# A change to a kernel

A Trainium2 kernel in Tile for eight cores. Each change is traced through the code before it is run; then its result is given, and at the end why.

## The inputs

From the reference program:

~~~python
kernel_name = 'mk_decoder_postln_d1_seqx_r8_92580d'
~~~

The reference program's inputs, by name, type and shape, before any split over the cores:

~~~text
x: bfloat16 [32, 56, 128]
ctx_1024: bfloat16 [32, 1500, 128]
L0_attn_w_qkv: bfloat16 [128, 384]
L0_attn_proj_matrix: bfloat16 [16, 8, 32]
L0_attn_w_out: bfloat16 [128, 128]
L0_attn_b_out: bfloat16 [128]
L0_xattn_Wq: bfloat16 [128, 128]
L0_xattn_bq: bfloat16 [128]
L0_xattn_Wk: bfloat16 [128, 128]
L0_xattn_bk: bfloat16 [128]
L0_xattn_Wv: bfloat16 [128, 128]
L0_xattn_bv: bfloat16 [128]
L0_xattn_Wo: bfloat16 [128, 128]
L0_xattn_bo: bfloat16 [128]
L0_ffn_W1: bfloat16 [128, 512]
L0_ffn_b1: bfloat16 [512]
L0_ffn_quantum_phases: bfloat16 [512]
L0_ffn_quantum_weights_real: bfloat16 [512]
L0_ffn_quantum_weights_imag: bfloat16 [512]
L0_ffn_W2: bfloat16 [512, 128]
L0_ffn_b2: bfloat16 [128]
~~~

## The kernel

This version passes the check below.

~~~python
import contextlib
import numpy as np
import ml_dtypes
import concourse.bass as bass
from concourse import mybir
BF = mybir.dt.bfloat16
F32 = mybir.dt.float32
ACT = mybir.ActivationFunctionType
ALU = mybir.AluOpType
ENG = mybir.EngineType
NQ = 56
NB = 4
KC = 125
NC = 12
EPS = 1e-5
MAGIC = 12582912.0
TWO_PI = float(2.0 * np.pi)
SCALE = float(1.0 / np.sqrt(8.0))
def input_shard_spec():
    core = ("core_a", "core_b", "hbm")
    return {"x": (core, None, None), "ctx_1024": (core, None, None)}
def _constants():
    p = np.arange(128)[:, None]
    ident = np.eye(128)
    kvmask = (p // 32 == (np.arange(32)[None] // 8)).astype(np.float32)
    pmask = (p // 8 == np.arange(16)[None]).astype(np.float32)
    eps = np.float32(1e-8)
    parts = []
    for _ in range(3):
        h = np.float32(ml_dtypes.bfloat16(eps))
        parts.append(h)
        eps = np.float32(eps - h)
    zep = np.zeros((128, 32))
    zep[0:3] = np.array(parts)[:, None]
    return np.concatenate([ident, kvmask, pmask, zep], 1).astype(ml_dtypes.bfloat16)
def _selections():
    m = np.arange(64)
    sel = np.zeros((128, 4, 64))
    for s in range(2):
        mine = m[m // 8 % 2 == s]
        sel[32 * (mine // 16) + mine % 16, s, mine] = 1
        sel[32 * (mine // 16) + 16 + mine % 16, 2 + s, mine] = 1
    return sel.reshape(128, 256).astype(ml_dtypes.bfloat16)
def kernel(tc, ins, outs):
    nc = tc.nc
    out = outs[0]
    x, ctx = ins["x"], ins["ctx_1024"]
    ca = nc.inline_tensor(_constants(), name="masks")
    cb = nc.inline_tensor(_selections(), name="selections")
    with contextlib.ExitStack() as es:
        one = es.enter_context(tc.tile_pool(name="one", bufs=1))
        wk = es.enter_context(tc.tile_pool(name="wk", bufs=3))
        pp = es.enter_context(tc.tile_pool(name="pp", bufs=5))
        ps_o = es.enter_context(tc.tile_pool(name="ps_o", bufs=1, space=bass.MemoryType.PSUM))
        ps_m = es.enter_context(tc.tile_pool(name="ps_m", bufs=3, space=bass.MemoryType.PSUM))
        head = es.enter_context(contextlib.ExitStack())
        ps_h = head.enter_context(tc.tile_pool(name="ps_h", bufs=4, space=bass.MemoryType.PSUM))
        es.enter_context(tc.manual_schedule(engines={ENG.PE, ENG.Activation, ENG.DVE, ENG.Pool, ENG.SP}))
        tiles = []
        def mtile(shape, dtype, tag, name):
            tiles.append(name)
            return ps_m.tile(shape, dtype, tag=tag, name=name)
        def mm(o, l, r, start=True, stop=True, **kw):
            return nc.tensor.matmul(o, l, r, start=start, stop=stop, skip_group_check=True, **kw)
        def mmc(o, l, r, start=True, stop=True):
            m = l.shape[-1]
            for j in range(0, m, 32):
                e = min(j + 32, m)
                mm(o[j:e], l[:, j:e], r, start, stop)
        def vcopy(o, i):
            return nc.vector.tensor_copy(out=o, in_=i)
        def acopy(o, i):
            return nc.scalar.copy(out=o, in_=i)
        def flat(t):
            return t.rearrange("p a b -> p (a b)")
        xt = one.tile([128, 2, 128], BF, name="xt")
        nc.vector.memset(xt[:], 0.0)
        xv = x.rearrange("(a b) n d -> b n a d", b=2)
        csa = one.tile([128, 208], BF, name="csa")
        ident, kvmask, pmask = csa[:, 0:128], csa[:, 128:160], csa[:, 160:176]
        zep = csa[:, 176:208]
        wqkv = one.tile([128, 384], BF, name="wqkv")
        proj = one.tile([128, 32], BF, name="proj")
        wraw = one.tile([128, 4, 128], BF, name="wraw")
        wkraw = wraw[:, 3, :]
        wout = one.tile([128, 128], BF, name="wout")
        w1 = one.tile([128, 512], BF, name="w1")
        w2 = one.tile([128, 4, 128], BF, name="w2")
        rows = one.tile([32, 128], BF, name="rows")
        brow = one.tile([128, 3, 128], BF, name="brow")
        b1row = one.tile([128, 512], BF, name="b1row")
        nc.vector.memset(rows[:], 0.0)
        nc.vector.memset(brow[:], 0.0)
        KEY = [0, 0, 0, 4]
        cT = [one.tile([128, 1504], BF, name=f"cT{b}") for b in range(NB)]
        wT = one.tile([128, 2, 128], BF, name="wT")
        wvT, woT = (wT[:, i, :] for i in range(2))
        wkh = one.tile([128, 16, 128], BF, name="wkh")
        wqk = one.tile([128, 16, 128], BF, name="wqk")
        bqb = one.tile([128, NQ], BF, name="bqb")
        cq = one.tile([128, 16], F32, name="cq")
        vv = [one.tile([128, NC, 8, 32], BF, name=f"vv{b}") for b in range(NB)]
        va = [one.tile([128, 4, 64], BF, name=f"va{b}") for b in range(NB)]
        def rows_of(b):
            return slice(64 * (b % 2), 64 * (b % 2) + NQ)
        crows = ctx.rearrange("b k d -> (b k) d")
        def load_ctx(b, lo, hi):
            r = 1500 * b - KEY[b]
            nc.sync.dma_start_transpose(out=cT[b][:, lo:hi], in_=crows[r + lo:r + hi])
        def load_w(e, i, n):
            e.dma_start(out=wraw[:, i, :], in_=ins["L0_xattn_" + n][:, :])
        nc.scalar.preload_act_table_set("natural_log_exp_and_others")
        nc.sync.dma_start(out=csa[:], in_=ca[:, :])
        nc.sync.dma_start(out=xt[0:NQ], in_=xv[0])
        nc.sync.dma_start(out=xt[64:64 + NQ], in_=xv[1])
        nc.gpsimd.dma_start(out=proj[:], in_=ins["L0_attn_proj_matrix"].rearrange("h d f -> (h d) f"))
        nc.sync.dma_start(out=wqkv[:], in_=ins["L0_attn_w_qkv"][:, :])
        load_w(nc.gpsimd, 3, "Wk")
        load_w(nc.gpsimd, 0, "Wv")
        load_w(nc.gpsimd, 1, "Wq")
        nc.gpsimd.dma_start(out=brow[0:1, 0, :], in_=ins["L0_attn_b_out"][None, :])
        nc.gpsimd.dma_start(out=rows[0:1, :], in_=ins["L0_xattn_bq"][None, :])
        load_ctx(0, 0, 752)
        load_ctx(0, 752, 1504)
        nc.sync.dma_start(out=wout[:], in_=ins["L0_attn_w_out"][:, :])
        nc.sync.dma_start(out=rows[1:2, :], in_=ins["L0_xattn_bv"][None, :])
        for i, n in enumerate(("quantum_phases", "quantum_weights_real", "quantum_weights_imag")):
            nc.sync.dma_start(out=rows[4 + 4 * i:8 + 4 * i, :], in_=ins["L0_ffn_" + n].rearrange("(c p) -> c p", p=128))
        load_ctx(1, 0, 1504)
        load_w(nc.sync, 2, "Wo")
        load_ctx(2, 0, 1504)
        load_ctx(3, 0, 1504)
        nc.sync.dma_start(out=brow[0:1, 1, :], in_=ins["L0_xattn_bo"][None, :])
        nc.sync.dma_start(out=brow[0:1, 2, :], in_=ins["L0_ffn_b2"][None, :])
        for g in range(4):
            hs = slice(4 * g, 4 * g + 4)
            nc.gpsimd.tensor_tensor(out=wkh[:, hs], in0=wkraw.unsqueeze(1).broadcast_to([128, 4, 128]),
                                    in1=pmask[:, hs].unsqueeze(2).broadcast_to([128, 4, 128]), op=ALU.mult)
        for b in range(4):
            nc.gpsimd.memset(vv[b][:, :, :, 16:32], 1.0)
        for b in (2, 3):
            nc.gpsimd.memset(va[b][:], 0.0)
            nc.gpsimd.memset(va[b][rows_of(b), :, 32:64], 1.0)
        nc.gpsimd.memset(b1row[:], 0.0)
        mhalf = one.tile([128, 1], F32, name="mhalf")
        nc.vector.memset(mhalf[:], -0.5)
        epsc = one.tile([128, 1], F32, name="epsc")
        nc.vector.memset(epsc[:], EPS)
        ones = one.tile([128, 128], BF, name="ones")
        nc.vector.memset(ones[:], 1.0)
        for b in range(2):
            nc.vector.memset(va[b][:], 0.0)
            nc.vector.memset(va[b][rows_of(b), :, 32:64], 1.0)
        x1b = one.tile([128, 2, 128], BF, name="x1b")
        x2b = one.tile([128, 2, 128], BF, name="x2b")
        x2T = one.tile([128, 2, 128], BF, name="x2T")
        frac = one.tile([128, 2, 4, 128], F32, name="frac")
        ob = one.tile([128, 2, 128], BF, name="ob")
        mine = one.tile([128, 2, 128], BF, name="mine")
        last = one.tile([64, 128], BF, name="last")
        got = one.tile([128, 8, 128], BF, name="got")
        got2 = one.tile([64, 8, 128], BF, name="got2")
        hello = one.tile([128, 8, 2], BF, name="hello")
        gotl = one.tile([64, 8, 128], BF, name="gotl")
        nc.vector.memset(x1b[:], 0.0)
        pbd = one.tile([128, 16, 32], BF, name="pbd")
        vecs = one.tile([128, 32], F32, name="vecs")
        qbd = [one.tile([128, 16, NQ], BF, name=f"qbd{b}") for b in range(NB)]
        ste = [one.tile([128, 9], F32, name=f"ste{i}") for i in range(4)]
        def stats_eps(r, sl, st):
            mv = wk.tile([128, 2], F32, tag="mv", name="mve")
            nc.vector.bn_stats(out=st[sl, 0:6], in_=r)
            nc.vector.bn_aggr(out=mv[sl], in_=st[sl])
            return mv
        def rstd_eps(mv, sl):
            rs = wk.tile([128, 1], F32, tag="rs", name="rse")
            nc.gpsimd.tensor_tensor(out=rs[sl], in0=mv[sl, 1:2], in1=mhalf[sl], op=ALU.pow)
            return rs
        def rstd_of(mv, sl, on_act, name):
            rs = wk.tile([128, 1], F32, tag="rs", name="rs" + name)
            if on_act:
                nc.scalar.activation(out=rs[sl], in_=mv[sl, 1:2], func=ACT.Ln, bias=epsc[sl])
                nc.scalar.activation(out=rs[sl], in_=rs[sl], func=ACT.Exp, scale=-0.5)
            else:
                nc.gpsimd.tensor_scalar(out=rs[sl], in0=mv[sl, 1:2], scalar1=EPS, scalar2=None, op0=ALU.add)
                nc.gpsimd.tensor_tensor(out=rs[sl], in0=rs[sl], in1=mhalf[sl], op=ALU.pow)
            return rs
        def stats(r, sl, name):
            st = wk.tile([128, 6], F32, tag="st", name="st" + name)
            mv = wk.tile([128, 2], F32, tag="mv", name="mv" + name)
            nc.vector.bn_stats(out=st[sl], in_=r)
            nc.vector.bn_aggr(out=mv[sl], in_=st[sl])
            return mv
        def normed(o, py, sl, mv, rs):
            return nc.vector.tensor_scalar(out=o, in0=py, scalar1=mv[sl, 0:1], scalar2=rs[sl], op0=ALU.subtract, op1=ALU.mult)
        def transpose(o, i, col):
            k, m = i.shape[0], i.shape[-1]
            idn = ident[0:k, 0:k] if k == 128 or i.base_partition() == 0 else ident[64:64 + k, 64:64 + k]
            if not col:
                return nc.tensor.transpose(o, i, idn)
            for j in range(0, m, 32):
                e = min(j + 32, m)
                nc.tensor.transpose(o[j:e], i[:, j:e], idn)
        def query(b, first, tile, tag):
            pg = []
            if first:
                for u in range(2):
                    pg.append(tile([128, 8, NQ], F32, tag=tag, name="pg"))
                    for h in range(8):
                        mm(pg[u][:, h, :], wkh[:, 8 * u + h, :], bqb[:], h == 0, False)
            x1T = yield
            for u in range(2):
                hs = slice(8 * u, 8 * u + 8)
                if first:
                    for h in range(8):
                        mm(pg[u][:, h, :], wqk[:, 8 * u + h, :], x1T, False, True)
                    (acopy if u else vcopy)(qbd[b][:, hs], pg[u][:])
                else:
                    p = tile([128, 8, NQ], F32, tag=tag, name="pg")
                    for h in range(8):
                        mmc(p[:, h, :], wqk[:, 8 * u + h, :], x1T)
                    nc.vector.tensor_tensor(out=qbd[b][:, hs], in0=p[:], in1=cq[:, hs].unsqueeze(2).broadcast_to([128, 8, NQ]),
                                            op=ALU.add)
                yield
        qf = [one.tile([128, 4, 128], BF, name=f"qf{a}") for a in range(2)]
        kfs = [None, None]
        def features(a, first):
            t_ = (lambda o, i: nc.tensor.transpose(o, i, ident)) if first else (lambda o, i: transpose(o, i, True))
            m_ = mm if first else mmc
            tile, tag = (ps_h.tile, "h") if first else (mtile, "m")
            px = tile([128, 128], BF, tag=tag, name="px")
            t_(px[:], xt[:, a, :])
            xT = wk.tile([128, 128], BF, tag="xT", name="xT")
            vcopy(xT[:], px[:])
            yield 70, 150, 0
            pq = tile([128, 2, 128], F32, tag=tag, name="pq")
            m_(pq[:, 0, :], wqkv[:, 128:256], xT[:])
            m_(pq[:, 1, :], wqkv[:, 0:128], xT[:])
            pv = tile([128, 128], F32, tag=tag, name="pv")
            m_(pv[:], xT[:], wqkv[:, 256:384])
            kqT = wk.tile([128, 2, 128], BF, tag="kqT", name="kqT")
            cp = acopy if first else vcopy
            cp(kqT[:], pq[:])
            for b in (2 * a, 2 * a + 1):
                s = rows_of(b)
                cp(va[b][s, :, 0:32], pv[s].rearrange("p (c j) -> p c j", c=4))
            yield 200, 750, 0
            ke = wk.tile([128, 512], BF, tag="ke", name="ke")
            kr = wk.tile([128, 512], BF, tag="kr", name="kr")
            qe = wk.tile([128, 4, 128], BF, tag="qe", name="qe")
            if first:
                pk = [ps_h.tile([128, 256], F32, tag="h", name="pk") for i in range(2)]
                for i in range(2):
                    mm(pk[i][:], kqT[:, 0, :], flat(pbd[:, 8 * i:8 * i + 8, :]))
            else:
                pk = tile([128, 512], F32, tag=tag, name="pk")
                m_(pk[:], kqT[:, 0, :], flat(pbd[:]))
                nc.scalar.activation(out=ke[:], in_=pk[:], func=ACT.Exp)
                yield 260, 0, 1500
                nc.vector.tensor_scalar(out=ke[:], in0=ke[:], scalar1=1.0, scalar2=None, op0=ALU.min)
                nc.vector.scalar_tensor_tensor(out=kr[:], in0=pk[:], scalar=1.0, in1=ke[:], op0=ALU.add, op1=ALU.max)
            pf = tile([128, 4, 128], F32, tag=tag, name="pf")
            for c in range(4):
                m_(pf[:, c, :], flat(pbd[:, 4 * c:4 * c + 4, :]), kqT[:, 1, :])
            if first:
                for i in range(2):
                    ci, cj = slice(256 * i, 256 * i + 256), slice(256 - 256 * i, 512 - 256 * i)
                    nc.scalar.activation(out=ke[:, ci], in_=pk[i][:], func=ACT.Exp)
                    nc.vector.tensor_scalar(out=kr[:, cj], in0=pk[1 - i][:], scalar1=0.0, scalar2=None, op0=ALU.max)
                nc.vector.tensor_scalar(out=ke[:], in0=ke[:], scalar1=1.0, scalar2=None, op0=ALU.min)
            nc.scalar.activation(out=qe[:], in_=pf[:], func=ACT.Exp)
            kfs[a] = (ke, kr) if first else (kr,)
            yield 270, 950, 600
            nc.vector.tensor_scalar(out=qe[:], in0=qe[:], scalar1=1.0, scalar2=None, op0=ALU.min)
            for w in ((slice(0, 64), slice(64, 128)) if first else (slice(0, 128),)):
                nc.vector.scalar_tensor_tensor(out=qf[a][:, :, w], in0=pf[:, :, w], scalar=1.0, in1=qe[:, :, w],
                                               op0=ALU.add, op1=ALU.max)
                yield 0, 950, 0
        def attend(b, first):
            a, h, sl = b // 2, 64 * (b % 2), rows_of(b)
            w = sl
            tile, tag = (ps_h.tile, "h") if first else (mtile, "m")
            m_ = mm if first else mmc
            pkv = tile([128, 8, 32], F32, tag=tag, name="pkv")
            for c in range(4):
                for i, f in enumerate(kfs[a]):
                    m_(flat(pkv[:, 2 * c:2 * c + 2, :]), f[:, 128 * c:128 * c + 128], va[b][:, c, :],
                       i == 0 and (not first or c == 0), i == len(kfs[a]) - 1)
            km = wk.tile([128, 8, 32], BF, tag="kvm", name="kvm")
            nc.vector.tensor_tensor(out=km[:], in0=pkv[:], in1=kvmask.unsqueeze(1).broadcast_to([128, 8, 32]),
                                    op=ALU.mult)
            yield 140, 340, 0
            pa = tile([128, 2, NQ], F32, tag=tag, name="pa")
            for c in range(4):
                mm(pa[32 * c:32 * c + 32, 1, :], zep, ones[:, 0:NQ], True, False)
            for t in (1, 0):
                for c in range(4):
                    mm(pa[32 * c:32 * c + 32, t, :], km[:, 2 * c + t, :], qf[a][:, c, w], False, True)
            zr = wk.tile([128, NQ], F32, tag="zr", name="zr")
            nc.vector.reciprocal(out=zr[:], in_=pa[:, 1, :])
            aT = wk.tile([128, NQ], BF, tag="aT", name="aT")
            nc.vector.tensor_tensor(out=aT[:], in0=pa[:, 0, :], in1=zr[:], op=ALU.mult)
            if first:
                py = tile([128, 128], F32, tag=tag, name="py")
                m_(py[sl], ones[:, 0:NQ], brow[:, 0, :], True, False)
                m_(py[sl], ident[:, sl], xt[:, a, :], False, False)
            yield 110, 680, 0
            if not first:
                py = tile([128, 128], F32, tag=tag, name="py")
                m_(py[sl], ones[:, 0:NQ], brow[:, 0, :], True, False)
                m_(py[sl], ident[:, sl], xt[:, a, :], False, False)
            m_(py[sl], aT[:], wout[:], False, True)
            mv = stats(py[sl], sl, "a")
            rs = rstd_of(mv, sl, first, "a")
            if not first:
                yield 210, 400, 850
            normed(x1b[sl, a, :], py[sl], sl, mv, rs)
            yield 0, 320, 0
            q = query(b, first, tile, tag)
            next(q)
            if first:
                yield
            pt = tile([128, 128], BF, tag=tag, name="pt")
            if first:
                nc.tensor.transpose(pt[:, sl], x1b[sl, a, :], ident[sl, sl])
            else:
                transpose(pt[:], x1b[:, a, :], True)
            x1T = wk.tile([128, NQ], BF, tag="x1T", name="x1T")
            vcopy(x1T[:], pt[:, sl])
            yield 70, 100, 0
            q.send(x1T[:])
            if not first:
                yield
            next(q)
            yield
        def keys(b, c):
            return cT[b][:, KEY[b] + KC * c:KEY[b] + KC * c + KC]
        def values(b, first):
            for g in range(3):
                p = mtile([128, 4, 128], F32, tag="m", name="pvv")
                for c in range(4):
                    (mm if first else mmc)(p[:KC, c, :], keys(b, 4 * g + c), wvT)
                (acopy if first else vcopy)(vv[b][:KC, 4 * g:4 * g + 4, :, 0:16],
                                            p[:KC].rearrange("k c (g d) -> k c g d", d=16))
                yield 270, 600, 0
        turnb = one.tile([128, 4, NQ], F32, name="turnb")
        recs = one.tile([128, 48 + NQ], F32, name="recs")
        nc.gpsimd.memset(recs[:], 1.0)
        def after(b, po):
            a, h, sl = b // 2, 64 * (b % 2), rows_of(b)
            oc = wk.tile([128, 4, NQ], BF, tag="oc", name="oc")
            vcopy(flat(oc[:]), po[:])
            yield 0, 350, 0
            pot = mtile([128, 4, 4, 32], BF, tag="m", name="pot")
            for i in range(4):
                transpose(pot[sl, 2 * (i % 2) + i // 2].rearrange("p a b -> p (a b)"), oc[:, i, :], True)
            rec = recs[:, 16 * b:16 * b + 16].rearrange("p (a b) -> p a b", a=4)
            nc.vector.reciprocal(out=rec[sl], in_=pot[sl, :, :, 16])
            o5 = ob[sl, a, :].rearrange("p (r j s d) -> p r j s d", r=2, j=4, s=2)
            for s in range(2):
                nc.vector.tensor_tensor(out=o5[:, :, :, s, :], in0=pot[sl, 2 * s:2 * s + 2, :, 8 * s:8 * s + 8],
                                        in1=rec[sl, 2 * s:2 * s + 2].unsqueeze(3).broadcast_to([NQ, 2, 4, 8]), op=ALU.mult)
            yield 270, 700, 0
            pt = mtile([128, 128], BF, tag="m", name="pto")
            transpose(pt[:], ob[:, a, :], True)
            oT = wk.tile([128, NQ], BF, tag="oT", name="oT")
            nc.vector.tensor_scalar(out=oT[:], in0=pt[:, sl], scalar1=vecs[:, 1:2], scalar2=None, op0=ALU.add)
            yield 70, 200, 0
            py = mtile([128, 128], F32, tag="m", name="pyx")
            m_ = mmc
            m_(py[sl], ones[:, 0:NQ], brow[:, 1, :], True, False)
            m_(py[sl], ident[:, sl], x1b[:, a, :], False, False)
            m_(py[sl], oT[:], woT, False, True)
            mv = stats(py[sl], sl, "b")
            rs = rstd_of(mv, sl, False, "b")
            yield 210, 400, 850
            normed(x2b[sl, a, :], py[sl], sl, mv, rs)
            yield 0, 320, 0
            pt = mtile([128, 128], BF, tag="m", name="ptx")
            transpose(pt[:], x2b[:, a, :], True)
            vcopy(x2T[:, a, sl], pt[:, sl])
            yield 70, 100, 0
            ph = mtile([128, 4, NQ], F32, tag="m", name="ph")
            for c in range(4):
                cs = slice(128 * c, 128 * c + 128)
                m_(ph[:, c, :], w1[:, cs], x2T[:, a, sl], True, True)
            t = wk.tile([128, 4, NQ], F32, tag="t", name="t")
            n = wk.tile([128, 4, NQ], F32, tag="n", name="n")
            e = nc.gpsimd
            nc.vector.scalar_tensor_tensor(out=t[:], in0=ph[:], scalar=0.1 / TWO_PI, in1=turnb[:], op0=ALU.mult, op1=ALU.add)
            e.tensor_scalar(out=n[:], in0=t[:], scalar1=MAGIC, scalar2=MAGIC, op0=ALU.add, op1=ALU.subtract)
            e.tensor_tensor(out=frac[:, a, :, sl], in0=t[:], in1=n[:], op=ALU.subtract)
            yield 260, 350, 0
        def after_last(b, po):
            a, sl = b // 2, rows_of(b)
            oc = wk.tile([128, 2, 2, NQ], BF, tag="oc", name="oc")
            pv = po.rearrange("p (r s n) -> p r s n", r=2, s=2)
            vcopy(oc[:, 0], pv[:, 0])
            acopy(oc[:, 1], pv[:, 1])
            py = ps_t.tile([128, 128], F32, tag="t", name="pyx")
            mm(py[sl], ones[:, 0:NQ], brow[:, 1, :], True, False)
            mm(py[sl], bvb[:], woT, False, False)
            mm(py[sl], ident[:, sl], x1b[:, a, :], False, False)
            yield
            pn = mtile([128, 2, NQ], F32, tag="m", name="pn")
            for t in (1, 0):
                for r in range(2):
                    for k in range(2):
                        mm(pn[64 * r:64 * r + 64, t, :], sel[:, 2 * t + k, :], oc[:, r, k, :], t == 1 and k == 0, True)
            rec = recs[:, 48:48 + NQ]
            nc.vector.reciprocal(out=rec, in_=pn[:, 1, :])
            oT = wk.tile([128, NQ], BF, tag="oT", name="oT")
            nc.vector.tensor_tensor(out=oT[:], in0=pn[:, 0, :], in1=rec, op=ALU.mult)
            yield
            mm(py[sl], oT[:], woT, False, True)
            nc.vector.bn_stats(out=ste[3][sl, 0:6], in_=py[sl])
            yield
            mv = wk.tile([128, 2], F32, tag="mv", name="mvx")
            nc.vector.bn_aggr(out=mv[sl], in_=ste[3][sl])
            rs = rstd_eps(mv, sl)
            yield
            normed(x2b[sl, a, :], py[sl], sl, mv, rs)
            yield
            ph = mtile([128, 4, NQ], F32, tag="m", name="ph")
            for i in range(2):
                mm(ph[:], ident, turns[:, i, :].unsqueeze(2).broadcast_to([128, 4, NQ]), i == 0, False)
            pt = mtile([128, 128], BF, tag="m", name="ptx")
            nc.tensor.transpose(pt[:, sl], x2b[sl, a, :], ident[sl, sl])
            vcopy(x2T[:, a, sl], pt[:, sl])
            yield
            for c in range(4):
                mm(ph[:, c, :], w1s[:, 128 * c:128 * c + 128], x2T[:, a, sl], False, True)
            yield
            n = wk.tile([128, 4, NQ], F32, tag="n", name="n")
            hs = [slice(0, 2), slice(2, 4)]
            for h in hs:
                nc.vector.tensor_scalar(out=n[:, h], in0=ph[:, h], scalar1=MAGIC, scalar2=MAGIC, op0=ALU.add, op1=ALU.subtract)
            for h in hs:
                nc.vector.tensor_tensor(out=frac[:, a, h, sl], in0=ph[:, h], in1=n[:, h], op=ALU.subtract)
            yield
        fl = one.tile([1, 1], mybir.dt.int32, name="fl")
        def count():
            n = 48 + NQ
            cl = one.tile([128, n], F32, name="cl")
            good = one.tile([128, n], BF, name="good")
            nc.vector.tensor_scalar(out=cl[:], in0=recs[:], scalar1=1e25, scalar2=1e-25, op0=ALU.min, op1=ALU.max)
            yield
            nc.vector.tensor_tensor(out=good[:], in0=cl[:], in1=recs[:], op=ALU.is_equal)
            yield
            pc = mtile([128, n], F32, tag="m", name="pc")
            mm(pc[0:1, :], ones[:, 0:1], good[:])
            yield
            nc.vector.tensor_reduce(out=fl[:], in_=pc[0:1, :], axis=mybir.AxisListType.X, op=ALU.min)
            yield
        pbm = one.tile([128, 896], BF, name="pbm")
        ocm = one.tile([128, 4, NQ], BF, name="ocm")
        mx = one.tile([112, 8, 3], F32, name="mx")
        mxs = one.tile([112, 8], F32, name="mxs")
        mxb = one.tile([112, 16], BF, name="mxb")
        hsel = one.tile([16, 8], BF, name="hsel")
        recm = one.tile([128, 4, 4], F32, name="recm")
        neg = one.tile([16, KC], BF, name="neg")
        bd = one.tile([16, 8, 112], BF, name="bd")
        oTm = one.tile([128, NQ], BF, name="oTm")
        stm = one.tile([128, 6], F32, name="stm")
        mvm = one.tile([128, 2], F32, name="mvm")
        rsm = one.tile([128, 1], F32, name="rsm")
        tm, nm = (one.tile([128, 4, NQ], F32, name=n) for n in ("tm", "nm"))
        def with_max():
            p0, p1, p2 = ps = [mtile([128, 512], F32, tag="m", name="pmx") for _ in range(3)]
            v, s, p, order = nc.vector, nc.scalar, nc.tensor, tc.alloc_semaphore("order")
            X = mybir.AxisListType.X
            used = [p0, p1, p2, pbm, ocm, mx, mxs, mxb, hsel, neg, bd, oTm, stm, mvm, rsm, tm, nm, csa, wT, w1, vecs, recm, ones,
                    brow, turnb, epsc, x1b, x2b, x2T, ob, frac] + qbd + cT + vv
            stages = []
            def on(e, *work):
                stages.append((e, work))
            def rowmax(b, h):
                on(p, *[lambda g=g: mm(ps[g][:112, 0:500], flat(qbd[b][:, 2 * h:2 * h + 2]),
                                       cT[b][:, KEY[b] + 500 * g:KEY[b] + 500 * g + 500]) for g in range(3)])
                on(v, *[lambda g=g: v.tensor_reduce(out=mx[:, h, g:g + 1], in_=ps[g][:112, 0:500], axis=X, op=ALU.max)
                        for g in range(3)])
            def chunk_scores(b, c):
                for u in range(2):
                    mm(ps[u][:KC, 0:448], keys(b, c), flat(qbd[b][:, 8 * u:8 * u + 8]), True, False)
                    i = mm(ps[u][:KC, 0:448], neg[:], flat(bd[:, 4 * u:4 * u + 4]), False, True)
                return i
            def chunk(b, c):
                on(p, lambda: chunk_scores(b, c))
                on(s, *[lambda u=u: s.activation(out=pbm[:KC, 448 * u:448 * u + 448], in_=ps[u][:KC, 0:448], func=ACT.Exp, scale=SCALE)
                        for u in range(2)])
                on(p, lambda: products_av(b, c, p2, pbm))
            def row(b):
                a, sl = b // 2, rows_of(b)
                for h in range(8):
                    rowmax(b, h)
                on(v, lambda: v.tensor_reduce(out=mxs[:], in_=mx[:], axis=X, op=ALU.max))
                on(v, lambda: vcopy(mxb[:, 0:8], mxs[:]))
                on(v, lambda: v.tensor_tensor(out=mxs[:], in0=mxs[:], in1=mxb[:, 0:8], op=ALU.subtract))
                on(v, lambda: vcopy(mxb[:, 8:16], mxs[:]))
                on(p, lambda: mm(p0[0:16, 0:112], mxb[:], ident[0:112, 0:112]))
                on(v, lambda: v.tensor_tensor(out=bd[:], in0=p0[0:16, 0:112].unsqueeze(1).broadcast_to([16, 8, 112]),
                                              in1=hsel.unsqueeze(2).broadcast_to([16, 8, 112]), op=ALU.mult))
                for c in range(NC):
                    chunk(b, c)
                on(v, lambda: vcopy(flat(ocm[:]), p2[:, 0:224]))
                pot = p0[:].rearrange("p (k j d) -> p k j d", k=4, j=4)
                at = [128 * (2 * (i % 2) + i // 2) for i in range(4)]
                on(p, *[lambda i=i: mm(p0[sl, at[i]:at[i] + 128], ocm[:, i, :], ident) for i in range(4)])
                on(v, lambda: v.reciprocal(out=recm[sl], in_=pot[sl, :, :, 16]))
                o5 = ob[sl, a, :].rearrange("p (r j s d) -> p r j s d", r=2, j=4, s=2)
                on(v, *[lambda i=i: v.tensor_tensor(out=o5[:, :, :, i, :], in0=pot[sl, 2 * i:2 * i + 2, :, 8 * i:8 * i + 8],
                                                    in1=recm[sl, 2 * i:2 * i + 2].unsqueeze(3).broadcast_to([NQ, 2, 4, 8]),
                                                    op=ALU.mult) for i in range(2)])
                on(p, lambda: mm(p1[:, 0:NQ], ob[sl, a, :], ident[sl, sl]))
                on(v, lambda: v.tensor_scalar(out=oTm[:], in0=p1[:, 0:NQ], scalar1=vecs[:, 1:2], scalar2=None, op0=ALU.add))
                on(p, lambda: mm(p0[sl, 0:128], ones[:, 0:NQ], brow[:, 1, :], True, False),
                   lambda: mm(p0[sl, 0:128], ident[:, sl], x1b[:, a, :], False, False),
                   lambda: mm(p0[sl, 0:128], oTm[:], woT, False, True))
                on(v, lambda: v.bn_stats(out=stm[sl], in_=p0[sl, 0:128]))
                on(v, lambda: v.bn_aggr(out=mvm[sl], in_=stm[sl]))
                on(s, lambda: s.activation(out=rsm[sl], in_=mvm[sl, 1:2], func=ACT.Ln, bias=epsc[sl]))
                on(s, lambda: s.activation(out=rsm[sl], in_=rsm[sl], func=ACT.Exp, scale=-0.5))
                on(v, lambda: normed(x2b[sl, a, :], p0[sl, 0:128], sl, mvm, rsm))
                on(p, lambda: mm(p1[:, 0:NQ], x2b[sl, a, :], ident[sl, sl]))
                on(v, lambda: vcopy(x2T[:, a, sl], p1[:, 0:NQ]))
                ph = p0[:, 0:4 * NQ].rearrange("p (c n) -> p c n", c=4)
                for c in range(4):
                    cs = slice(128 * c, 128 * c + 128)
                    on(p, lambda c=c, cs=cs: mm(ph[:, c, :], w1[:, cs], x2T[:, a, sl], True, True))
                on(v, lambda: v.scalar_tensor_tensor(out=tm[:], in0=ph, scalar=0.1 / TWO_PI, in1=turnb[:], op0=ALU.mult, op1=ALU.add))
                on(v, lambda: v.tensor_scalar(out=nm[:], in0=tm[:], scalar1=MAGIC, scalar2=MAGIC, op0=ALU.add, op1=ALU.subtract))
                on(v, lambda: v.tensor_tensor(out=frac[:, a, :, sl], in0=tm[:], in1=nm[:], op=ALU.subtract))
            on(v, lambda: v.memset(neg[:], -1.0))
            on(v, lambda: v.tensor_tensor(out=hsel[:], in0=ident[0:16, 0:8], in1=ident[0:16, 8:16], op=ALU.add))
            for b in range(NB):
                row(b)
            with tc.tile_critical(name="with_max", done={(order, len(stages)): used}):
                for k, (e, work) in enumerate(stages):
                    if k:
                        e.wait_ge(order, k)
                    for w in work:
                        i = w()
                    i.then_inc(order, 1)
        turn = one.tile([128, 4], F32, name="turn")
        tmp = one.tile([128, 4], F32, name="tmp")
        sc = one.tile([128, 2, 4], F32, name="sc")
        wrs, wis = (one.tile([128, 4], F32, name=n) for n in ("wrs", "wis"))
        turns = one.tile([128, 2, 4], BF, name="turns")
        b1c = one.tile([128, 4], F32, name="b1c")
        sel = one.tile([128, 4, 64], BF, name="sel")
        w1s = one.tile([128, 512], BF, name="w1s")
        bvb = one.tile([128, NQ], BF, name="bvb")
        def phases():
            p = nc.gpsimd
            p.tensor_scalar(out=turn[:], in0=vecs[:, 4:8], scalar1=1.0 / TWO_PI, scalar2=None, op0=ALU.mult)
            p.tensor_scalar(out=tmp[:], in0=turn[:], scalar1=MAGIC, scalar2=MAGIC, op0=ALU.add, op1=ALU.subtract)
            p.tensor_tensor(out=sc[:, 0, :], in0=turn[:], in1=tmp[:], op=ALU.subtract)
            p.tensor_scalar(out=sc[:, 1, :], in0=sc[:, 0, :], scalar1=0.25, scalar2=None, op0=ALU.add)
            p.tensor_scalar(out=tmp[:], in0=sc[:, 1, :], scalar1=MAGIC, scalar2=MAGIC, op0=ALU.add, op1=ALU.subtract)
            p.tensor_tensor(out=sc[:, 1, :], in0=sc[:, 1, :], in1=tmp[:], op=ALU.subtract)
            p.tensor_scalar(out=tmp[:], in0=vecs[:, 12:16], scalar1=0.1, scalar2=None, op0=ALU.mult)
            p.tensor_tensor(out=wrs[:], in0=vecs[:, 8:12], in1=tmp[:], op=ALU.mult)
            p.tensor_tensor(out=wis[:], in0=vecs[:, 12:16], in1=tmp[:], op=ALU.mult)
        def biased():
            pb1 = mtile([128, 4], F32, tag="m", name="pb1")
            for c in range(4):
                mmc(pb1[:, c:c + 1], b1row[:, 128 * c:128 * c + 128], ones[:, 0:1])
            vcopy(b1c[:], pb1[:])
            nc.vector.tensor_scalar(out=w1s[:], in0=w1[:], scalar1=0.1 / TWO_PI, scalar2=None, op0=ALU.mult)
            vcopy(bvb[:], vecs[:, 1:2].broadcast_to([128, NQ]))
            p = nc.gpsimd
            p.tensor_scalar(out=b1c[:], in0=b1c[:], scalar1=0.1 / TWO_PI, scalar2=None, op0=ALU.mult)
            p.tensor_tensor(out=turn[:], in0=sc[:, 0, :], in1=b1c[:], op=ALU.add)
            p.tensor_copy(out=turnb[:], in_=turn[:].unsqueeze(2).broadcast_to([128, 4, NQ]))
            p.tensor_copy(out=turns[:, 0, :], in_=turn[:])
            p.tensor_tensor(out=turn[:], in0=turn[:], in1=turns[:, 0, :], op=ALU.subtract)
            p.tensor_copy(out=turns[:, 1, :], in_=turn[:])
            yield
        def load_vecs():
            pv = mtile([128, 32], BF, tag="m", name="pvec")
            nc.tensor.transpose(pv[:], rows[:], ident[0:32, 0:32])
            vcopy(vecs[:], pv[:])
        junk = ps_o.tile([128, 224], F32, tag="o", name="junk")
        def warm(n):
            for _ in range(n):
                mm(junk[:, 0:64], ones[:], ones[:, 0:64])
        def products(g):
            p = ps_h.tile([128, 4, 128], F32, tag="h", name="pqk")
            mm(flat(p[:]), wraw[:, 1, :], flat(wkh[:, 4 * g:4 * g + 4]))
            acopy(wqk[:, 4 * g:4 * g + 4], p[:])
        f0, s0, s1 = features(0, True), attend(0, True), attend(1, False)
        v0 = values(0, True)
        warm(40)
        next(f0)
        for i in range(2):
            hs = slice(8 * i, 8 * i + 8)
            nc.vector.tensor_tensor(
                out=pbd[:, hs], in0=proj[:].unsqueeze(1).broadcast_to([128, 8, 32]),
                in1=pmask[:, hs].unsqueeze(2).broadcast_to([128, 8, 32]), op=ALU.mult)
        warm(9)
        next(f0)
        warm(9)
        next(f0)
        pw = mtile([128, 128], BF, tag="m", name="pw")
        nc.tensor.transpose(pw[:], wraw[:, 0, :], ident)
        acopy(wvT, pw[:])
        products(0)
        products(1)
        next(f0)
        next(s0)
        next(f0)
        products(2)
        next(s0)
        products(3)
        next(v0)
        load_vecs()
        vcopy(bqb[:], vecs[:, 0:1].broadcast_to([128, NQ]))
        next(s0)
        next(s0)
        next(v0)
        next(v0)
        warm(12)
        next(s0)
        warm(8)
        next(s0)
        pw = mtile([128, 128], BF, tag="m", name="pwo")
        nc.tensor.transpose(pw[:], wraw[:, 2, :], ident)
        vcopy(woT, pw[:])
        pw = mtile([128, 16], F32, tag="m", name="pcq")
        for h in range(16):
            mm(pw[:, h:h + 1], wkh[:, h, :], bqb[:, 0:1])
        vcopy(cq[:], pw[:])
        phases()
        head.close()
        main = es.enter_context(contextlib.ExitStack())
        ps_s = main.enter_context(tc.tile_pool(name="ps_s", bufs=2, space=bass.MemoryType.PSUM, reuse_waits="tile"))
        AV_, S_, E_ = 120, 460, 800
        FEATURES = [(70, 150, 0, 1), (200, 750, 0, 2), (260, 0, 0, 1, 478), (270, 800, 0, 1, 478), (0, 820, 0, 0)]
        ATTEND = [(140, 340, 0, 1), (110, 680, 0, 1), (210, 400, 900, 1), (0, 320, 0, 0), (70, 100, 0, 1),
                  (230, 540, 0, 1), (230, 540, 0, 1)]
        VALUES = [(270, 600, 0, 1)] * 3
        AFTER = [(0, 350, 0, 0), (270, 700, 0, 1), (70, 200, 0, 1), (210, 400, 900, 1), (0, 320, 0, 0), (70, 100, 0, 1),
                 (130, 320, 0, 1)]
        side = []
        clock = {"pe": 0, "dve": 0, "act": 0, "start": 0}
        free = [0, 0, 0]
        FAR = 10 ** 9
        def add(g, costs, dls, ready=0):
            side.append({"g": g, "c": list(costs), "d": list(dls), "t": ready, "held": []})
        def begin(e):
            t = max(clock["pe"], e["t"])
            n = e["c"][0][3]
            return max(t, sorted(free)[n - 1]) if n else t
        def part(e):
            t = begin(e)
            p, d, late, n = e["c"][0][:4]
            act = e["c"][0][4] if len(e["c"][0]) > 4 else 0
            next(e["g"], None)
            e["c"].pop(0)
            e["d"].pop(0)
            if p:
                clock["pe"] = t + p
            done = t + p
            if d:
                done = clock["dve"] = max(clock["dve"], t + (p + 190 if p else 0)) + d
            for k in e["held"]:
                free[k] = done
            e["held"] = []
            if act:
                done = clock["act"] = max(clock["act"], t + p + 190) + act
            for _ in range(n):
                k = min(range(3), key=lambda j: free[j])
                free[k] = FAR if late or act else done
                if late or act:
                    e["held"].append(k)
            e["t"] = done + 150 + late
            if not e["c"]:
                next(e["g"], None)
                side.remove(e)
        def step():
            clock["start"] = max(clock["act"], clock["pe"] + 190)
            clock["act"] = clock["start"] + E_
            clock["pe"] += AV_
            while True:
                end = max(clock["act"], clock["start"] + E_) - 190 - S_ + 40
                able = [e for e in side if begin(e) + e["c"][0][0] <= end]
                if not able:
                    break
                part(min(able, key=lambda e: e["d"][0]))
        def scores(prev):
            clock["pe"] = max(clock["pe"], prev + 60) + S_
        def finish(i):
            while True:
                due = [e for e in side if e["d"][0] <= i]
                if not due:
                    break
                part(min(due, key=lambda e: begin(e)))
        def by(last, n, gap=1.0):
            return [last - gap * (n - 1 - i) for i in range(n)]
        def both(f, *more):
            yield from f
            for m in more:
                add(*m, clock["dve"])
        def clears():
            for t in (ob, x2b):
                nc.vector.memset(t[:], 0.0)
            yield
            for h in (NQ, 64 + NQ):
                nc.vector.memset(x2T[:, :, h:h + 8], 0.0)
                nc.vector.memset(frac[:, :, :, h:h + 8], 0.0)
            yield
            for t in (mine, last):
                nc.vector.memset(t[:], 0.0)
            for t in ste:
                nc.vector.memset(t[:, 6:8], 0.0)
                nc.vector.memset(t[:, 8:9], 128 * EPS)
            yield
        nc.sync.dma_start(out=b1row[0:1, :], in_=ins["L0_ffn_b1"][None, :])
        nc.sync.dma_start(out=w1[:], in_=ins["L0_ffn_W1"][:, :])
        nc.sync.dma_start(out=w2[:], in_=ins["L0_ffn_W2"].rearrange("(c p) d -> p c d", p=128))
        nc.sync.dma_start(out=flat(sel[:]), in_=cb[:, :])
        add(s1, ATTEND, by(11, 7))
        add(biased(), [(20, 500, 0, 1)], (21,), 12000)
        add(values(1, False), VALUES, (13, 17, 21))
        add(clears(), [(0, 300, 0, 0)] * 3, (11, 12, 20))
        add(both(features(1, False), (attend(2, False), ATTEND, by(22, 7, 1.3)), (attend(3, False), ATTEND, by(34, 7, 1.5))),
            FEATURES, by(12, 5))
        add(values(2, False), VALUES, (25, 29, 33))
        add(values(3, False), VALUES, (37, 41, 45))
        pend = []
        cur = [None]
        def products_av(b, c, po, pt_):
            for r in range(2):
                for j in range(4):
                    g = 4 * r + j
                    i = mm(po[32 * j:32 * j + 32, 112 * r:112 * r + 112], vv[b][:KC, c, g, :], pt_[:KC, 112 * g:112 * g + 112],
                       c == 0 and r == 0, c == NC - 1)
            return i
        def flush():
            b, c, pt_ = pend.pop(0)
            if c == 0:
                cur[0] = ps_o.tile([128, 224], F32, tag="o", name=f"po{b}")
            po = cur[0]
            products_av(b, c, po, pt_)
            if c == NC - 1 and b < NB - 1:
                g = after(b, po)
                add(g, AFTER, by(12 * b + 26, 7, 1.5), clock["pe"] + 190)
        for b in range(NB):
            for c in range(NC):
                finish(12 * b + c)
                s = ps_s.tile([128, 2, 512], F32, tag="s", name="s")
                pb = pp.tile([128, 896], BF, tag="p", name="p")
                for u in range(2):
                    mmc(s[:KC, u, 0:448], keys(b, c), flat(qbd[b][:, 8 * u:8 * u + 8]))
                scores(clock["start"])
                nc.scalar.activation(out=pb[:KC].rearrange("p (u k) -> p u k", u=2), in_=s[:KC, :, 0:448],
                                     func=ACT.Exp, scale=SCALE)
                pend.append((b, c, pb))
                if len(pend) > 2:
                    flush()
                step()
        finish(1000)
        while pend:
            flush()
        main.close()
        cc = es.enter_context(tc.collective(replica_groups=[list(range(8))], shared_outs=[got[:], got2[:], gotl[:], hello[:]], sems=4))
        ps_t = es.enter_context(tc.tile_pool(name="ps_t", bufs=4, space=bass.MemoryType.PSUM, reuse_waits="tile"))
        sn = one.tile([128, 2, 4], F32, name="sn")
        av = one.tile([128, 4], F32, name="av")
        dA = one.tile([128, 4, 128], BF, name="dA")
        sb = one.tile([128, 2, 4, 128], BF, name="sb")
        def sines(a, w, c=slice(0, 4)):
            nc.scalar.activation(out=sb[:, a, c, w], in_=frac[:, a, c, w], func=ACT.Sin, scale=TWO_PI)
        def ffn(a, w, o, st, tile, tag, parts):
            n = w.stop - w.start
            sl = slice(0, n)
            pz = ps_t.tile([128, 4, n], F32, tag="t", name="pz")
            for c in range(4):
                cs = slice(128 * c, 128 * c + 128)
                mm(pz[:, c, :], b1row[:, cs], ones[:, 0:n], c == 0, False)
                mm(pz[:, c, :], w1[:, cs], x2T[:, a, w], False, False)
            yield
            ab = wk.tile([128, 4, 128], BF, tag="ab", name="ab")
            for c in range(4):
                mm(pz[:, c, :], dA[:, c, :], sb[:, a, c, w], False, True)
            for c in parts:
                nc.scalar.activation(out=ab[:, c, 0:n], in_=pz[:, c], func=ACT.Relu)
            yield
            py = tile([128, 128], F32, tag=tag, name="pyf")
            mm(py[sl], ones[:, 0:n], brow[:, 2, :], True, False)
            mm(py[sl], ident[:, w], x2b[:, a, :], False, False)
            yield
            for c in range(4):
                mm(py[sl], ab[:, c, 0:n], w2[:, c, :], False, c == 3)
            yield
            mv = stats_eps(py[sl], sl, st)
            rs = rstd_eps(mv, sl)
            yield
            normed(o, py[sl], sl, mv, rs)
            yield
        def broadcast(k, o, i):
            return cc.remote_dma_broadcast_einops(o, i, remote_sem=cc.sems[k], repeat="R p f -> S p R f")
        ov = out.rearrange("(r a b) n d -> b a n r d", a=2, b=2)
        def store(b, i):
            nc.sync.dma_start(out=ov[b % 2, b // 2], in_=i)
        w0, w2_, w3 = slice(0, 128), slice(0, 64), slice(64, 128)
        whole, halves = [slice(0, 4)], [slice(0, 2), slice(2, 4)]
        send = [lambda: broadcast(3, hello[:], ones[:, 0:2]), lambda: broadcast(0, got[:], mine[:, 0, :]),
                lambda: broadcast(1, got2[:], mine[0:64, 1, :]), lambda: broadcast(2, gotl[:], last[:])]
        def forwards():
            return (ffn(0, w0, mine[:, 0, :], ste[0], mtile, "m", halves), ffn(1, w2_, mine[0:64, 1, :], ste[1], ps_t.tile, "t", whole),
                    ffn(1, w3, last[:], ste[2], mtile, "m", halves))
        def amplitude(c):
            return nc.vector.tensor_scalar(out=dA[:, c, :], in0=ident, scalar1=av[:, c:c + 1], scalar2=None, op0=ALU.mult)
        g3, (f0, f2, f3), cn = after_last(3, cur[0]), forwards(), count()
        next(g3)
        nc.scalar.activation(out=sn[:], in_=sc[:], func=ACT.Sin, scale=TWO_PI)
        sines(0, w0)
        sines(1, w2_)
        next(g3)
        next(f0)
        next(cn)
        nc.vector.tensor_tensor(out=av[:], in0=sn[:, 1, :], in1=wrs[:], op=ALU.mult)
        nc.vector.tensor_tensor(out=tmp[:], in0=sn[:, 0, :], in1=wis[:], op=ALU.mult)
        next(cn)
        nc.vector.tensor_tensor(out=av[:], in0=av[:], in1=tmp[:], op=ALU.add)
        next(g3)
        next(f2)
        amplitude(0)
        next(g3)
        for c in range(1, 4):
            amplitude(c)
        next(cn)
        next(f0)
        next(f2)
        next(cn)
        next(g3)
        rv = nc.values_load(fl[0:1, 0:1], min_val=0, max_val=128)
        with tc.If(rv < 128, preferred_fallthrough_block=False) as bad:
            nc.scalar.preload_act_table_set("natural_log_exp_and_others")
            with_max()
            nc.scalar.preload_act_table_set("trig_and_small")
            sines(0, w0)
            sines(1, slice(0, 128))
            incs = [send[0]()]
            for k, g in enumerate(forwards()):
                for _ in g:
                    pass
                incs.append(send[k + 1]())
        with bad.Else():
            send[0]()
            next(f0)
            next(g3)
            next(f0)
            next(g3)
            next(f0)
            next(f2)
            next(f2)
            next(g3)
            for c in halves:
                sines(1, w3, c)
            next(f3)
            next(f0)
            send[1]()
            next(f2)
            next(f3)
            next(f3)
            next(f2)
            send[2]()
            for _ in f3:
                pass
            send[3]()
        cc.wait_inc(cc.sems[3], incs[0], acquire=[hello[:]])
        cc.wait_inc(cc.sems[0], incs[1], acquire=[got[:]])
        for b in range(2):
            store(b, got[rows_of(b)])
        cc.wait_inc(cc.sems[1], incs[2], acquire=[got2[:]])
        store(2, got2[0:NQ])
        cc.wait_inc(cc.sems[2], incs[3], acquire=[gotl[:]])
        store(3, gotl[0:NQ])
~~~

## The check

Each version is built for the chip and then run in the instruction-level simulator with its race detector on. The run must end, and the outputs must be finite and agree with the reference within bounds. A version can fail by a data race, a semaphore race, a deadlock, NaN or inf, wrong values, a read of memory that it has not written, or a refusal by the build. The simulator fills memory that was never written with NaN and refuses most reads of bytes that still belong to an earlier tile. Tile gives a tile its slot at its first write; tiles of one tag take their slots in the order in which the code first writes them, while other ready work may be reordered; a deadlock over slots is found when the kernel is built.

## Change 1, to the kernel above

~~~diff
--- before.py
+++ after.py
@@ -393,24 +393,24 @@
             yield 260, 350, 0
         def after_last(b, po):
             a, sl = b // 2, rows_of(b)
-            oc = wk.tile([128, 2, 2, NQ], BF, tag="oc", name="oc")
+            oc = [wk.tile([128, 2, NQ], BF, tag=f"oc{r}", name=f"oc{r}") for r in range(2)]
             pv = po.rearrange("p (r s n) -> p r s n", r=2, s=2)
-            vcopy(oc[:, 0], pv[:, 0])
-            acopy(oc[:, 1], pv[:, 1])
+            vcopy(oc[0][:], pv[:, 0])
+            acopy(oc[1][:], pv[:, 1])
             py = ps_t.tile([128, 128], F32, tag="t", name="pyx")
             mm(py[sl], ones[:, 0:NQ], brow[:, 1, :], True, False)
             mm(py[sl], bvb[:], woT, False, False)
             mm(py[sl], ident[:, sl], x1b[:, a, :], False, False)
             yield
-            pn = mtile([128, 2, NQ], F32, tag="m", name="pn")
+            pn = [mtile([128, NQ], F32, tag="m", name=f"pn{t}") for t in range(2)]
             for t in (1, 0):
                 for r in range(2):
                     for k in range(2):
-                        mm(pn[64 * r:64 * r + 64, t, :], sel[:, 2 * t + k, :], oc[:, r, k, :], t == 1 and k == 0, True)
+                        mm(pn[t][64 * r:64 * r + 64], sel[:, 2 * t + k, :], oc[r][:, k, :], k == 0, k == 1)
             rec = recs[:, 48:48 + NQ]
-            nc.vector.reciprocal(out=rec, in_=pn[:, 1, :])
+            nc.vector.reciprocal(out=rec, in_=pn[1][:])
             oT = wk.tile([128, NQ], BF, tag="oT", name="oT")
-            nc.vector.tensor_tensor(out=oT[:], in0=pn[:, 0, :], in1=rec, op=ALU.mult)
+            nc.vector.tensor_tensor(out=oT[:], in0=pn[0][:], in1=rec, op=ALU.mult)
             yield
             mm(py[sl], oT[:], woT, False, True)
             nc.vector.bn_stats(out=ste[3][sl, 0:6], in_=py[sl])
@@ -419,11 +419,12 @@
             nc.vector.bn_aggr(out=mv[sl], in_=ste[3][sl])
             rs = rstd_eps(mv, sl)
             yield
-            normed(x2b[sl, a, :], py[sl], sl, mv, rs)
-            yield
             ph = mtile([128, 4, NQ], F32, tag="m", name="ph")
             for i in range(2):
                 mm(ph[:], ident, turns[:, i, :].unsqueeze(2).broadcast_to([128, 4, NQ]), i == 0, False)
+            yield
+            normed(x2b[sl, a, :], py[sl], sl, mv, rs)
+            yield
             pt = mtile([128, 128], BF, tag="m", name="ptx")
             nc.tensor.transpose(pt[:, sl], x2b[sl, a, :], ident[sl, sl])
             vcopy(x2T[:, a, sl], pt[:, sl])
@@ -467,7 +468,7 @@
         rsm = one.tile([128, 1], F32, name="rsm")
         tm, nm = (one.tile([128, 4, NQ], F32, name=n) for n in ("tm", "nm"))
         def with_max():
-            p0, p1, p2 = ps = [mtile([128, 512], F32, tag="m", name="pmx") for _ in range(3)]
+            p0, p1, p2 = ps = [ps_t.tile([128, 512], F32, tag="t", name="pmx") for _ in range(3)]
             v, s, p, order = nc.vector, nc.scalar, nc.tensor, tc.alloc_semaphore("order")
             X = mybir.AxisListType.X
             used = [p0, p1, p2, pbm, ocm, mx, mxs, mxb, hsel, neg, bd, oTm, stm, mvm, rsm, tm, nm, csa, wT, w1, vecs, recm, ones,
@@ -793,7 +794,8 @@
             yield
             for c in range(4):
                 mm(py[sl], ab[:, c, 0:n], w2[:, c, :], False, c == 3)
-            yield
+                if c % 2:
+                    yield
             mv = stats_eps(py[sl], sl, st)
             rs = rstd_eps(mv, sl)
             yield
@@ -808,30 +810,35 @@
         whole, halves = [slice(0, 4)], [slice(0, 2), slice(2, 4)]
         send = [lambda: broadcast(3, hello[:], ones[:, 0:2]), lambda: broadcast(0, got[:], mine[:, 0, :]),
                 lambda: broadcast(1, got2[:], mine[0:64, 1, :]), lambda: broadcast(2, gotl[:], last[:])]
-        def forwards():
-            return (ffn(0, w0, mine[:, 0, :], ste[0], mtile, "m", halves), ffn(1, w2_, mine[0:64, 1, :], ste[1], ps_t.tile, "t", whole),
-                    ffn(1, w3, last[:], ste[2], mtile, "m", halves))
+        def forwards(tile, tag):
+            return (ffn(0, w0, mine[:, 0, :], ste[0], tile, tag, halves), ffn(1, w2_, mine[0:64, 1, :], ste[1], ps_t.tile, "t", whole),
+                    ffn(1, w3, last[:], ste[2], tile, tag, halves))
         def amplitude(c):
-            return nc.vector.tensor_scalar(out=dA[:, c, :], in0=ident, scalar1=av[:, c:c + 1], scalar2=None, op0=ALU.mult)
-        g3, (f0, f2, f3), cn = after_last(3, cur[0]), forwards(), count()
+            if c < 2:
+                return nc.vector.tensor_scalar(out=dA[:, c, :], in0=ident, scalar1=av[:, c:c + 1], scalar2=None, op0=ALU.mult)
+            return nc.scalar.activation(out=dA[:, c, :], in_=ident, func=ACT.Copy, scale=av[:, c:c + 1])
+        g3, (f0, f2, f3), cn = after_last(3, cur[0]), forwards(mtile, "m"), count()
         next(g3)
         nc.scalar.activation(out=sn[:], in_=sc[:], func=ACT.Sin, scale=TWO_PI)
         sines(0, w0)
-        sines(1, w2_)
         next(g3)
         next(f0)
         next(cn)
         nc.vector.tensor_tensor(out=av[:], in0=sn[:, 1, :], in1=wrs[:], op=ALU.mult)
         nc.vector.tensor_tensor(out=tmp[:], in0=sn[:, 0, :], in1=wis[:], op=ALU.mult)
-        next(cn)
         nc.vector.tensor_tensor(out=av[:], in0=av[:], in1=tmp[:], op=ALU.add)
+        amplitude(2)
+        amplitude(3)
+        sines(1, w2_)
         next(g3)
         next(f2)
+        next(cn)
+        next(g3)
         amplitude(0)
+        amplitude(1)
+        next(cn)
         next(g3)
-        for c in range(1, 4):
-            amplitude(c)
-        next(cn)
+        next(f0)
         next(f0)
         next(f2)
         next(cn)
@@ -844,7 +851,7 @@
             sines(0, w0)
             sines(1, slice(0, 128))
             incs = [send[0]()]
-            for k, g in enumerate(forwards()):
+            for k, g in enumerate(forwards(ps_t.tile, "t")):
                 for _ in g:
                     pass
                 incs.append(send[k + 1]())
@@ -855,12 +862,13 @@
             next(f0)
             next(g3)
             next(f0)
-            next(f2)
+            next(f3)
             next(f2)
             next(g3)
             for c in halves:
                 sines(1, w3, c)
-            next(f3)
+            next(f2)
+            next(f2)
             next(f0)
             send[1]()
             next(f2)
@@ -873,9 +881,9 @@
             send[3]()
         cc.wait_inc(cc.sems[3], incs[0], acquire=[hello[:]])
         cc.wait_inc(cc.sems[0], incs[1], acquire=[got[:]])
-        for b in range(2):
-            store(b, got[rows_of(b)])
+        store(0, got[rows_of(0)])
         cc.wait_inc(cc.sems[1], incs[2], acquire=[got2[:]])
+        store(1, got[rows_of(1)])
         store(2, got2[0:NQ])
         cc.wait_inc(cc.sems[2], incs[3], acquire=[gotl[:]])
         store(3, gotl[0:NQ])
~~~

### Trace

1. Hunks in diff order.
 - `after_last`: `oc` (tag "oc") becomes two tiles, tags "oc0" and "oc1". `pn` becomes two "m" tiles with new start flags. The `ph` turns matmuls move ahead of `normed`.
 - `with_max`: `pmx` moves from tag "m" (3 slots) to `ps_t` tag "t" (4 slots).
 - `ffn`: one more yield, inside the `w2` loop.
 - `forwards` takes tile and tag. `amplitude` for c of 2 and 3 goes to ScalarE.
 - The order before the If, the If's `forwards` pool, the order in the Else, and the place of `store(1, ...)` all change.

2. Are the generator steps still matched to their calls?
 - `ffn` now has: 1 `pz`; 2 `ab`; 3 `py` start; 4 `w2` c=0,1; 5 `w2` c=2,3; 6 stats; 7 `normed`.
 - `after_last` has: 1 `oc`; 2 `pn`; 3 `bn_stats`; 4 `rs`; 5 `ph` turns; 6 `normed`; 7 `x2T`; 8 `w1s`; 9 `frac`.
 - Before the If: g3 1, g3 2, f0 1, cn 1, g3 3, f2 1, cn 2, g3 4, cn 3, g3 5, f0 2, f0 3, f2 2, cn 4, g3 6.
 - In the Else: f0 4, g3 7, f0 5, g3 8, f0 6, f3 1, f2 3, g3 9, sines, f2 4, f2 5, f0 7, `send[1]`, f2 6, f3 2, f3 3, f2 7, `send[2]`, then f3 4 to 7 by the loop and `send[3]`.
 - Each send follows step 7 of its own generator, so every broadcast source is complete when sent.

3. Do the reads keep their producers?
 - `count` step 1 reads `recs`. Its columns 48 on are written in g3 2, which comes earlier.
 - f0 2 reads `dA` for all c: amplitudes 2 and 3 are issued right after the `av` sum, and 0 and 1 after g3 4. All precede f0 2. `sb[:, 0]` comes from `sines(0, w0)`.
 - f2 2 reads `sb[:, 1, c, 0:64]`, written by the moved `sines(1, w2_)`, still before it.
 - f0 3 reads `x2b[:, 0]`, made by batches 0 and 1 in the main loop.
 - f2 3 contracts over all 128 partitions of `x2b[:, 1, :]`; batch 3's rows come from g3 6 before the If, and the pad rows from `clears`.
 - f3 1 now precedes the sines. It needs only `x2T[:, 1, 64:128]`: columns 64 to 119 from g3 7, and 120 to 127 zeroed in `clears`. f3 2 reads `sb` after `sines(1, w3, c)`. No read loses its writer.

4. Does the new `pn` accumulate correctly? `mm(pn[t][64 * r:64 * r + 64], ..., k == 0, k == 1)` starts each (t, r) at k=0 and adds at k=1. The Trainium skill's PSUM page says a starting matmul clears its bank over the quadrants written. r=0 covers quadrants 0 and 1, r=1 covers 2 and 3, and each t has its own bank. The group's next matmul comes directly after its start, so no start falls between. All 128 rows get a value before `reciprocal(out=rec, in_=pn[1][:])`. The operand `oc[r][:, k, :]` is the same [128, 56] that `oc[:, r, k, :]` was. The sums are unchanged.

5. "m" slots before the If, three in all. First writes in code order: pn[1], pn[0], pc, ph (g3 5), pyf (f0 3).
 - pn[1] ends with the reciprocal, and pn[0] with the `oT` multiply, both in g3 2. So ph and pyf find two free slots even while pc still waits for `tensor_reduce` in cn 4.
 - At the If, ph and f0's pyf are live, with their last uses in the Else; pc is done. One "m" slot is free.
 - Would the If branch then starve for "m"? The old `with_max` would have asked for three. The new line takes them from `ps_t`, and `forwards(ps_t.tile, "t")` takes the rest there, so the If branch opens no "m" tile.

6. "t" slots, four in all. Before the If: pyx, f0's pz, f2's pz.
 - pyx is last read by `normed` in g3 6, before the If. f0's pz ends with the Relu in f0 2, and f2's pz in f2 2. All three are finished at the If.
 - The If takes three for pmx, then pz, py, pz, py, pz, py one generator after another. The pmx tiles end with the critical section, so these recycle.
 - In the Else, f3's pz and f2's py need two slots.
 - No slot is held by a later instruction of the other branch.

7. "m" in the Else: ptx takes the slot pc had. f3's pyf (f3 3) comes after g3 9, which ends ph, and after f0 7, which ends f0's pyf. A slot is free by then: ptx, last read by the `x2T` copy in g3 7, has given its own back. The PE stream never waits on something issued behind it.

8. Does an accumulation held open across the If survive? ph has had its turns matmuls and pyf its `brow` and `x2b` ones. Each sits in its own bank. Between, the Else's matmuls go to ptx, pz and other tiles in other banks, so no start clears their bits. In the If branch ph and the old pyf are not used again; fresh tiles are made. Sums stay right on both paths.

9. wk tags across the If. `ab` has three slots, two of them live (f0's and f2's) and one free; the If's three generators each release `ab` before the next writes one. That is enough. `mv` and `rs` of g3 are finished at g3 6. The new tags "oc0" and "oc1" add 3 x 2 x 224 bytes, 1344 per partition before padding; a small growth.

10. `with_max` in the new pool. `ps[g][:112, 0:500]` and `ps[u][:KC, 0:448]` fit a [128, 512] fp32 tile, one 2 KiB bank. p0, p1 and p2 are in `used`, so the critical section carries their dependencies as before; their slots' earlier readers are `normed` on VectorE and Relu on ScalarE. The name `ps_t` is bound before the call. How `reuse_waits="tile"` treats a critical section's first write is not printed; nothing printed contradicts it.

11. ScalarE amplitude: `activation(out=dA[:, c, :], in_=ident, func=ACT.Copy, scale=av[:, c:c + 1])`. The Trainium skill's ScalarE page allows a [128, 1] pointer operand as scale, and says copy is in every table set, so the Sin set serves it. `av` is fp32, the output bf16 in SBUF, columns disjoint from VectorE's. The product ident times av is the same number. ScalarE waits for `av`, which VectorE makes from `sn`, issued earlier on ScalarE: no cycle. The builder's own handling of Copy with a pointer scale is not shown.

12. PSUM neighbours: oc[0] by VectorE and oc[1] by ScalarE both read po's bank, as one tile, and dependencies are tracked per bank between engines, so they are serialised. The earlier `ph` turns write touches its own bank while VectorE reads pyx in `bn_aggr`'s neighbourhood; different banks.

13. Stores: `store(1, got[rows_of(1)])` reads `got` after the waits on both `sems[0]` and `sems[1]`; `got` was acquired at the first. Each sem is still waited on once with its own `incs`. The target `ov[1, 0]` is the same.

14. Weighing. No order, slot or value fault was found. The riskiest access is the pmx tiles in "t" while ph and pyf stay open in "m"; it closes because pyx's last read, `normed(x2b[sl, a, :], py[sl], ...)`, and both Relu reads come before the If, leaving all four "t" slots to the branch. The remaining doubt is the critical section with this pool's reuse waits. The forecast is that the version passes.

Verdict before the run: it passes the check (chance of passing: 85 in 100).

### Result

The version passed the check.

## Why change 1 passed

A near version deadlocked:

~~~text
concourse.bass_interp.DeadlockException: Deadlock detected!
Tile pmx_2387 (needed by I-3907, InstRemoteWaitInc from kernel.py::539) is waiting for a slot of tag 'm' of pool 'ps_m' (bufs=3); all of that tag's slots are held by ph_2349, pmx_2386, pyf_2359.
If the tiles on a line above must be live at the same time, raise bufs= for their tag or give some of them another tag.
Core 0, ins I-3908, InstRemoteWaitInc from kernel.py::539 deadlocked waiting for instruction I-3907, InstRemoteWaitInc from kernel.py::539 to start in instruction I-3908
[cut]
~~~

From that version to this one:

~~~diff
--- before.py
+++ after.py
@@ -469,5 +469,5 @@
         tm, nm = (one.tile([128, 4, NQ], F32, name=n) for n in ("tm", "nm"))
         def with_max():
-            p0, p1, p2 = ps = [mtile([128, 512], F32, tag="m", name="pmx") for _ in range(3)]
+            p0, p1, p2 = ps = [ps_t.tile([128, 512], F32, tag="t", name="pmx") for _ in range(3)]
             v, s, p, order = nc.vector, nc.scalar, nc.tensor, tc.alloc_semaphore("order")
             X = mybir.AxisListType.X
@@ -811,12 +811,12 @@
         send = [lambda: broadcast(3, hello[:], ones[:, 0:2]), lambda: broadcast(0, got[:], mine[:, 0, :]),
                 lambda: broadcast(1, got2[:], mine[0:64, 1, :]), lambda: broadcast(2, gotl[:], last[:])]
-        def forwards():
-            return (ffn(0, w0, mine[:, 0, :], ste[0], mtile, "m", halves), ffn(1, w2_, mine[0:64, 1, :], ste[1], ps_t.tile, "t", whole),
-                    ffn(1, w3, last[:], ste[2], mtile, "m", halves))
+        def forwards(tile, tag):
+            return (ffn(0, w0, mine[:, 0, :], ste[0], tile, tag, halves), ffn(1, w2_, mine[0:64, 1, :], ste[1], ps_t.tile, "t", whole),
+                    ffn(1, w3, last[:], ste[2], tile, tag, halves))
         def amplitude(c):
             if c < 2:
                 return nc.vector.tensor_scalar(out=dA[:, c, :], in0=ident, scalar1=av[:, c:c + 1], scalar2=None, op0=ALU.mult)
             return nc.scalar.activation(out=dA[:, c, :], in_=ident, func=ACT.Copy, scale=av[:, c:c + 1])
-        g3, (f0, f2, f3), cn = after_last(3, cur[0]), forwards(), count()
+        g3, (f0, f2, f3), cn = after_last(3, cur[0]), forwards(mtile, "m"), count()
         next(g3)
         nc.scalar.activation(out=sn[:], in_=sc[:], func=ACT.Sin, scale=TWO_PI)
@@ -852,5 +852,5 @@
             sines(1, slice(0, 128))
             incs = [send[0]()]
-            for k, g in enumerate(forwards()):
+            for k, g in enumerate(forwards(ps_t.tile, "t")):
                 for _ in g:
                     pass
~~~

The tight place is the If. Before it, `ph` (g3 step 5) and f0's `pyf` (step 3) are opened under tag "m". Both are still read in the Else arm: `ph` by the `frac` subtract, `pyf` by f0's stats and `normed`. Tag "m" has three slots, so one is left.

The near version kept `p0, p1, p2 = ps = [mtile([128, 512], F32, tag="m", name="pmx") for _ in range(3)]`, three tiles that the critical section uses together. Its message lists the holders as `ph_2349`, `pmx_2386` and `pyf_2359`, with `pmx_2387` waiting. The first pmx took the last slot. The last reads of `ph` and `pyf` stand in the Else arm, after the If arm in the code, and the first pmx is held until the critical section, which needs all three, is done; so no holder could free a slot for the second.

This version takes pmx by `ps_t.tile([128, 512], F32, tag="t", name="pmx")`. Of the four "t" slots none is needed at the If: `pyx` is last read by `normed` in g3 step 6, and f0's and f2's `pz` by their Relus, all issued earlier. `forwards(ps_t.tile, "t")` keeps the arm's `pyf` tiles off "m" too, where only one slot would be left; that move alone was not run. The rule on slots comes from the message.

On a chip. No chip run of this version is shown, and a pass in the simulator leaves that open.

The trace in hindsight. The forecast was right, by the right cause. Steps 5 and 6 decided it: `ph` and `pyf` live in "m", all four "t" slots free at the If.

Step 4 holds in "The operand `oc[r][:, k, :]` is the same [128, 56]": the values agree. Step 9 holds in "1344 per partition": the old tag "oc" stays for `after`, whose [128, 4, NQ] tile already fixes its size at 448 bytes, and the two new tags add 2 x 3 x 224 = 1344, so the figure holds.

Step 2 is false in "Each send follows step 7 of its own generator" for `send[0]`, which has no generator: it broadcasts `ones`, filled at the start, so its source is complete all the same. Step 13 is false in "after the waits on both `sems[0]` and `sems[1]`" if execution is meant: here a `cc.wait_inc` runs nothing itself and holds back later accesses of the buffers in its `acquire=`, and `got` is in that of the first alone, so of these two counts `store(1, got[rows_of(1)])` waits for the one on `sems[0]` alone. That count is the one that `got` needs, so the conclusion stands. The result settles, for the check, the doubt in step 11 on Copy with a pointer scale; of the one in step 10 on `reuse_waits="tile"` with the critical section it settles only that the build accepts it, since nothing printed shows that the run took the If arm.

To carry over. When tiles are opened before an If and last read in its Else arm, count them as held through the If arm, and check that each tag the If arm draws on has enough other slots for the tiles it needs at once.
